# A change to a kernel

A Trainium2 kernel in raw Bass. Each change is traced through the code before it is run; then its result is given, and at the end why.

## The inputs

From the reference program:

~~~python
kernel_name = 'mk_gnn_resnorm_d4_gnn_r8_47b7a5'
~~~

The reference program's inputs, by name, type and shape:

~~~text
x: float32 [12500, 64]
src: int32 [412500]
dst: int32 [412500]
edge_attr_32: float32 [412500, 32]
edge_type_64: int32 [412500]
edge_weight1: float32 [412500, 1]
L0_gnn_basis: float32 [64, 64, 64]
L0_gnn_comp: float32 [64, 64]
L0_gnn_bias: float32 [64]
L0_gnn_res_w: float32 [64, 64]
L0_gnn_res_b: float32 [64]
L0_gnn_gamma: float32 [64]
L0_gnn_beta: float32 [64]
L1_gnn_W1: float32 [64, 128]
L1_gnn_b1: float32 [128]
L1_gnn_W2: float32 [128, 64]
L1_gnn_b2: float32 [64]
L2_gnn_mW1: float32 [160, 128]
L2_gnn_mb1: float32 [128]
L2_gnn_mW2: float32 [128, 64]
L2_gnn_mb2: float32 [64]
L2_gnn_uW1: float32 [128, 128]
L2_gnn_ub1: float32 [128]
L2_gnn_uW2: float32 [128, 64]
L2_gnn_ub2: float32 [64]
~~~

## The kernel

This version passes the check below. Parts that the changes do not touch are left out, as marked.

~~~python
import numpy as np
import concourse.bass as bass
from concourse import mybir
from contextlib import ExitStack
F32 = mybir.dt.float32
I32 = mybir.dt.int32
BF16 = mybir.dt.bfloat16
ALU = mybir.AluOpType
ACT = mybir.ActivationFunctionType
AX = mybir.AxisListType
N = 12500
E = 412500
P = 128
NT = 98
NP = NT * P
LAST = N - (NT - 1) * P
K = 24
KB = 26
EB = K * P
NB = 135
# ... lines 21 to 28 left out
KA = 25
NA = -(-E // (P * KA))
LA = -(-E // P) - (NA - 1) * KA
# ... lines 32 to 34 left out
W = 5
# ... lines 36 to 45 left out
def build(nc, x, xT, meta, metaA, dstp, d0, d0s, jrow, half, dstr, wgt, efT, base, basa, ident, iota, basis, compT, l0v, res_wT,
          W1, l1b1, W2, l1b2, mW1, mb1, mW2, mb2, uW1, ub1, uW2, ub2, out):
    ctx = ExitStack()
    with ctx:
# ... lines 50 to 76 left out
        acc = sb("acc", [P, ACCW])
# ... lines 78 to 82 left out
        G = [big[:, j * KB * P:(j + 1) * KB * P] for j in range(2)]
        OH = [big[:, (j + 2) * KB * P:(j + 3) * KB * P] for j in range(2)]
# ... lines 85 to 87 left out
        PT_ = ctx.enter_context(nc.psum_tensor("ps", [P, 4096], F32))
        PS = [PT_[:, 512 * i:512 * (i + 1)] for i in range(8)]
# ... lines 90 to 93 left out
        def bc_f(v, t=NT, f=64):
            return v.unsqueeze(2).to_broadcast([P, t, f])
        def bc_t(v, t, f):
            return v.unsqueeze(1).to_broadcast([P, t, f])
# ... lines 98 to 130 left out
        def at(b, n):
            return type(b) is int and b == n
        def reg(e, v):
            return v if type(v) is int else e.snap(v)
# ... lines 135 to 144 left out
        def ytab(sm, block, s):
# ... lines 146 to 202 left out
            def _(e):
                link = chain(e, sm["sp"])
                flags = chain(e, sm["fl"])
                outside = (lambda: nc.gpsimd.tensor_copy(da, di),
# ... lines 207 to 211 left out
                           lambda: nc.gpsimd.tensor_tensor(da, da, da, ALU.mult),
# ... lines 213 to 272 left out
            def _(e):
# ... lines 274 to 293 left out
                link(nc.vector.scalar_tensor_tensor(out=sa, in0=sa, scalar=1.0, in1=sb_, op0=ALU.add, op1=ALU.mult))
# ... lines 295 to 309 left out
                    e.dma_start(d, sr).then_inc(sm["v"], 16)
                for c in range(10):
                    if c < 8:
                        e.wait_ge(sm["we"], c + 1)
                        nc.scalar.activation(R3[0][:, :, 8 * c:8 * c + 8], wps(c), ACT.Copy).then_inc(sm["w0"], 1)
                    if 1 <= c < 9:
                        e.wait_ge(sm["w1"], c)
                        nc.scalar.activation(R3[1][:, :, 8 * c - 8:8 * c], Wt[c - 1], ACT.Copy).then_inc(sm["w2"], 1)
                    if c >= 2:
                        e.wait_ge(sm["w3"], c - 1)
                        nc.scalar.activation(R3[2][LO, :, 8 * c - 16:8 * c - 8], Wt[c - 2][LO], ACT.Copy).then_inc(sm["ws"], 1)
                evac(e, 1, "ca", lambda d, sr: nc.scalar.activation(d, sr, ACT.Copy), range(NT))
                e.wait_ge(sm["v"], 16 * len(loads))
        phase(["wq0", "wq1", "wq2", "wq3", "wc", "we", "l", "go", "v", "sl", "w0", "w1", "w2", "w3", "ws", "x0", "x1", "sp", "d", "fl", "fc", "fm", "m", "cv", "ca", "y0", "y1", "y2", "y3"], ytab)
        def typed_pass(sm, block, s):
            table = Yd.rearrange("n (r o) -> (n r) o", o=64)
            def loc(name, shape, dt=F32):
                return s.enter_context(nc.sbuf_tensor(name, shape, dt))
            gv = [big[:, KA * 65 * j:KA * 65 * (j + 1)].rearrange("p (k f) -> p k f", f=65) for j in range(2)]
            o0, o1 = KA * 130, KA * 130 + KA * P
            oh = big[:, o0:o1].rearrange("p (k n) -> p k n", n=P)
            aj = [Z[:, 0:HD].bitcast(BF16), big[:, o1:o1 + HD].bitcast(BF16)]
            aw = [a.rearrange("p (c k d) -> p c k d", c=NT, k=KA) for a in aj]
            ring = [loc(f"ring{j}", [P, RS], BF16) for j in range(2)]
            one = [ring[j][:, 0:GM * W * NT].rearrange("p (k v) -> p k v", v=W * NT) for j in range(2)]
            oex = [ring[j][:, GM * W * NT:GM * (W + 1) * NT].rearrange("p (k v) -> p k v", v=NT) for j in range(2)]
            olo = [ring[j][:, GM * (W + 1) * NT:RS].rearrange("p (k v) -> p k v", v=P) for j in range(2)]
            rl = [loc(f"rl{j}", [P, KA]) for j in range(2)]
            cl = [loc(f"cl{j}", [P, 2 * KA], I32) for j in range(2)]
            vw = [loc(f"vw{j}", [P, 2 * KA]) for j in range(2)]
            TL = -(-LA // 3)
            chunks = [slice(GC * g, GC * (g + 1) if g < GN - 1 else KA) for g in range(GN)]
            def copied(b, t):
                return 3 * b + t // 3 + 1
            ag = [PS[0][0:65, P * j:P * (j + 1)] for j in range(2)]
            pw = [PS[0][:, 2 * P + KA * j:2 * P + KA * (j + 1)] for j in range(2)]
            iof = PS[1][:, 0:W * NT]
            trip = [PT_[:, 1024 + 1536 * q:2560 + 1536 * q].rearrange("p (s x) -> p s x", s=3)[:, :, 0:W * NT].rearrange(
                "p s (d c) -> p c s d", c=NT) for q in range(2)]
            wgt_ = [mt[j][:, MA - KA:MA].bitcast(F32) for j in range(2)]
            def two(v):
                return v.rearrange("p (s k) -> p s k", k=KA)
            def sync(e):
                def load(b, j):
                    e.dma_start(mt[j][:, :], metaA[b]).then_inc(sm[f"m{j}"], 16)
                def store(b, j, i):
                    if at(b, NA - 1):
                        e.wait_ge(sm[f"av{(TL - 1) % 3}"], copied(b, TL - 1))
                    else:
                        e.wait_ge(sm[f"av{(TR - 1) % 3}"], reg(e, copied(b, TR - 1)))
                    e.dma_start(Aj[j][i], aj[j]).then_inc(sm[f"o{j}"], 16)
                def turn(b, j, i):
                    if type(b) is not int or b + 2 < NA:
                        b = reg(e, b)
                        e.wait_ge(sm["pw"], reg(e, b + 1))
                        load(b + 2, j)
                    store(b, j, i)
                load(0, 0)
                load(1, 1)
                short_blocks(e, turn, NA)
                for j in range(2):
                    e.wait_ge(sm[f"m{j}"], 16 * (NA // 2 + 1 - j))
                    e.wait_ge(sm[f"o{j}"], 16 * (NA // 2 + 2 - j))
            def gpsimd(e):
                def turn(b, j, i):
                    if not at(b, 0):
                        e.wait_ge(sm["pe"], reg(e, b))
                    e.wait_ge(sm["ix"], reg(e, b + 1))
                    e.sem_inc(sm["pool"], 1)
                    for k in range(LA if at(b, NA - 1) else KA):
                        e.indirect_dma_start(
                            gv[j][:, k, 0:64], None, table,
                            bass.IndirectOffsetOnAxis(ap=ix[j][:, k:k + 1], axis=0)).then_inc(sm[f"g{j}"], 16)
                short_blocks(e, turn, NA)
            def vector(e):
                for h in range(4):
                    n = min(P, W * NT - P * h)
                    nc.vector.tensor_scalar(iof[:, P * h:P * h + n], io[:, 0:n], float(P * h), None,
                                            ALU.add).then_inc(sm["io"], 1)
                nc.vector.memset(oex[1][:, GM - 1, :], 0.0).then_inc(sm["io"], 1)
# ... lines 390 to 399 stand in the diff
                    nc.vector.tensor_tensor(vw[j][:, KA:2 * KA], mt[j][:, 3 * KA + 1:4 * KA + 1], mt[j][:, 2 * KA:3 * KA],
                                            ALU.subtract)
                    nc.vector.tensor_tensor(rl[j][:, :], mt[j][:, 2 * KA:3 * KA], mt[j][:, 3 * KA:3 * KA + 1].to_broadcast([P, KA]),
                                            ALU.subtract).then_inc(sm["pr"], 1)
                    e.wait_ge(sm["pr"], n)
                    nc.vector.scalar_tensor_tensor(out=two(vw[j][:, :]), in0=two(vw[j][:, :]), scalar=float(NT),
                                                   in1=bc_t(cl[j][:, 0:KA], 2, KA), op0=ALU.mult,
                                                   op1=ALU.add).then_inc(sm["vw"], 1)
                def group(j, g, n):
                    r, k = g % 2, chunks[g]
                    m = k.stop - k.start
                    nc.vector.tensor_tensor(one[r][:, 0:m, :], bc_t(iof, m, W * NT), bc_f(vw[j][:, k], m, W * NT), ALU.is_equal)
                    nc.vector.tensor_tensor(oex[r][:, 0:m, :], bc_t(iof[:, 0:NT], m, NT),
                                            bc_f(vw[j][:, KA:2 * KA][:, k], m, NT), ALU.is_equal)
                    nc.vector.tensor_tensor(olo[r][:, 0:m, :], bc_t(iof[:, 0:P], m, P),
                                            bc_f(cl[j][:, KA:2 * KA][:, k], m, P), ALU.is_equal).then_inc(sm[f"gb{g}"], 1)
                def add(b, j):
                    at = e.value_load(basea[0:1, bass.ds(b, 1)], min_val=0, max_val=N)
                    dst = acc[0:65, bass.ds(at, P)]
# ... lines 419 to 454 stand in the diff
            def tensor(e):
                e.sem_inc(sm["pe"], 1)
# ... lines 457 to 462 stand in the diff
                        r = g % 2
                        q = 2 + 3 * ((j + t) % 2) + k % 3
                        if c == 0:
                            e.wait_ge(sm[f"gb{g}"], n)
                        if k % 3 == 0:
                            if t >= 2 or not first:
                                e.wait_ge(sm[f"av{(t - 2) % 3}"], done[(t - 2) // 3 + 1])
                        nc.tensor.matmul(PS[q][:, 0:W * NT], olo[r][:, c, :], one[r][:, c, :], start=True, stop=False)
                        pr, pc = (r, c - 1) if c else (1 - r, GC - 1 if g else GM - 1)
# ... lines 472 to 482 stand in the diff
                e.sem_inc(sm["o1"], 16)
                def turn(b, j, i):
                    done = [reg(e, 3 * b + h) for h in (1, 2, 3)]
                    e.wait_ge(sm[f"o{j}"], 16 * i + 16)
                    for t in range(TL if at(b, NA - 1) else TR):
                        e.wait_ge(sm[f"cm{t % 3}"], done[t // 3])
                        m = min(3, KA - 3 * t)
                        nc.scalar.activation(aw[j][:, :, 3 * t:3 * t + m, :], trip[(j + t) % 2][:, :, 0:m, :],
                                             ACT.Copy).then_inc(sm[f"av{t % 3}"], 1)
                short_blocks(e, turn, NA)
            choose(sm, block, {"sync": sync, "gpsimd": gpsimd, "vector": vector, "tensor": tensor, "scalar": scalar},
                   general(sm, table, True, False))
        def conv(table, tag, stores):
            def body(sm, block, s):
                wz = big[:, 0:NT * 96].bitcast(BF16).rearrange("p (t f) -> p t f", f=192)
                HB = HD + P - D
                b0 = NT * 96 + HB // 2
                buf = [big[:, NT * 96:b0].bitcast(BF16),
                       s.enter_context(nc.sbuf_tensor(f"cb{tag}0", [P, HB], BF16))[:, :],
                       s.enter_context(nc.sbuf_tensor(f"cb{tag}1", [P, HB], BF16))[:, :],
                       Z[:, 0:HB // 2].bitcast(BF16)]
                rest = [s.enter_context(nc.sbuf_tensor(f"cr{tag}{j}", [P, PT * 64], F32))[:, :].rearrange("p (t f) -> p t f", f=64)
                        for j in range(2)]
                tt = [s.enter_context(nc.sbuf_tensor(f"ct{tag}{j}", [P, 64], F32)) for j in range(2)]
                tp = [s.enter_context(nc.sbuf_tensor(f"cp{tag}{j}", [P, 192], BF16)) for j in range(2)]
                sel = [s.enter_context(nc.sbuf_tensor(f"cs{tag}{j}", [P, D], BF16)) for j in range(2)]
                pa = [PS[j][:, 0:192] for j in range(2)]
                pt = [PS[2 + j][0:64, 0:D] for j in range(2)]
                def load(e, h, b, j, i):
                    u = 2 * j + h
                    if type(b) is int:
                        e.wait_ge(sm["zf"], 3)
                    e.wait_ge(sm["fr"], 2 * b + (h + 1))
                    e.dma_start(buf[u][:, 0:HD], Aj[j][i][:, HD * h:HD * (h + 1)]).then_inc(sm[f"w{u}"], 16)
                def sync(e):
                    blocks(e, lambda b, j, i: load(e, 0, b, j, i), NA)
                def scalar(e):
                    def split():
                        for c in range(PC_N + 1):
                            if c < PC_N:
                                nc.scalar.activation(wz[:, PC[c], 0:64], z3[:, PC[c], :], ACT.Copy).then_inc(sm["s1"], 1)
                            if c:
                                e.wait_ge(sm["s2"], c)
                                nc.scalar.activation(wz[:, PC[c - 1], 64:128], rest[(c - 1) % 2], ACT.Copy).then_inc(sm["s3"], 1)
                        e.wait_ge(sm["s1"], PC_N)
                        e.wait_ge(stored, stores)
                        e.wait_ge(sm["zf"], 4)
                    blocks(e, lambda b, j, i: load(e, 1, b, j, i), NA, split)
                def vector(e):
                    e.sem_inc(sm["ce"], 16)
                    e.sem_inc(sm["ct"], 2)
                    for u in range(3):
                        nc.vector.memset(buf[u][:, HD:HB], 0.0).then_inc(sm["zf"], 1)
                    for c in range(PC_N + 1):
                        if c < PC_N:
                            e.wait_ge(sm["s1"], c + 1)
                            if c >= 2:
                                e.wait_ge(sm["s5"], c - 1)
                            nc.vector.tensor_tensor(rest[c % 2], z3[:, PC[c], :], wz[:, PC[c], 0:64],
                                                    ALU.subtract).then_inc(sm["s2"], 1)
                        if c:
                            e.wait_ge(sm["s3"], c)
                            nc.vector.tensor_tensor(wz[:, PC[c - 1], 128:192], rest[(c - 1) % 2], wz[:, PC[c - 1], 64:128],
                                                    ALU.subtract).then_inc(sm["s5"], 1)
                    e.wait_ge(sm["s2"], PC_N)
                    e.wait_ge(stored, stores)
                    nc.vector.memset(buf[3][:, HD:HB], 0.0).then_inc(sm["zf"], 1)
                    def add(b, j):
                        at = e.value_load(basea[0:1, bass.ds(b, 1)], min_val=0, max_val=N)
                        e.wait_ge(sm["tr"], b + 3)
                        e.wait_ge(sm["ct"], b + 2)
                        dst = acc[0:64, bass.ds(at, D)]
                        nc.vector.tensor_tensor(dst, dst, pt[j], ALU.add).then_inc(sm["ct"], 1)
                    def turn(b, j, i):
                        if type(b) is not int or b:
                            add(b - 1, 1 - j)
                        t, p = tt[j][0:D, :], tp[j][0:D, :]
                        e.wait_ge(sm["tr"], b + 1)
                        nc.vector.tensor_scalar(sel[j][0:D, :], io[0:D, 0:D], slot[0:D, bass.ds(b, 1)], None,
                                                ALU.is_equal).then_inc(sm["ce"], 1)
# ... lines 563 to 575 left out
                def tensor(e):
# ... lines 577 to 586 left out
                    def turn(b, j, i):
                        e.wait_ge(sm["ce"], 8 * b + 4)
                        for h in range(2):
                            e.wait_ge(sm[f"w{2 * j + h}"], 16 * i + 16)
                            for c in range(NT // 2):
                                t = NT // 2 * h + c
                                if type(b) is int and t % PT == 0:
# ... lines 594 to 597 left out
                            if h == 0 and (type(b) is not int or b):
# ... lines 599 to 617 left out
        def general(sm, table, typed, wide, stores=0):
# ... lines 619 to 695 left out
            def vector(e):
# ... lines 697 to 703 left out
                def f(b, k, c):
# ... lines 705 to 710 left out
                    if typed:
                        nc.vector.scalar_tensor_tensor(out=iS, in0=mI[:, 0:1], scalar=float(NR), in1=mI[:, 1:2],
                                                       op0=ALU.mult, op1=ALU.add)
# ... lines 714 to 719 left out
                    link(nc.vector.tensor_scalar(S, PS[0][:, 0:P], dF, None, ALU.is_equal))
                    link(nc.vector.tensor_tensor(tmp, S, LT, ALU.mult))
# ... lines 722 to 725 left out
                    link(nc.vector.tensor_tensor(oF, oF, cN, ALU.mult))
# ... lines 727 to 733 left out
                    elif typed:
                        nc.vector.tensor_scalar(msg[:, 0:64], msg[:, 0:64], wS, None, ALU.mult).then_inc(sm["sv"], 1)
# ... lines 736 to 748 left out
        def ln_vector(e, link, sm, src, d, sq, pre=None):
            def step(p):
                if p < NPC:
# ... lines 752 to 755 left out
                    nc.vector.scalar_tensor_tensor(out=d[:, c, :], in0=bc_f(st1[:, c], PT), scalar=-1.0 / 64,
                                                   in1=src[:, c, :], op0=ALU.mult, op1=ALU.add).then_inc(sm["ld"], 1)
# ... lines 758 to 760 left out
                if p == NPC:
                    nc.vector.tensor_scalar(st2[:, :], st2[:, :], 1.0 / 64, EPS, ALU.mult, ALU.add).then_inc(sm["v"], 1)
# ... lines 763 to 769 left out
        def dense0(sm, block, s):
# ... lines 771 to 782 left out
            def at(p):
                return -(-PT * (p + 1) // 4) - 1
# ... lines 785 to 795 left out
            def _(e):
                e.wait_ge(sm["w"], 16)
                e.wait_ge(sm["one"], 3)
                for g, (t0, n) in enumerate(GRP):
                    e.wait_ge(sm[f"x{g % 3}"], 16 * (g // 3 + 1))
                    if g >= 3:
                        e.wait_ge(sm["rl"], g - 2)
# ... lines 803 to 814 left out
            def _(e):
# ... lines 816 to 819 left out
                link(nc.vector.tensor_scalar(neg, bias, -1.0, None, ALU.mult))
                for g, (t0, n) in enumerate(GRP):
                    c = real(g)
                    e.wait_ge(sm["rl"], g + 1)
# ... lines 824 to 828 left out
                nc.vector.tensor_scalar(mean, mean, -1.0 / N, None, ALU.mult).then_inc(sm["bd"], 1)
                e.wait_ge(sm["bq"], NPC)
                link(nc.vector.tensor_reduce(var, sqs, AX.X, ALU.add))
                nc.vector.tensor_scalar(var, var, 1.0 / N, EPS, ALU.mult, ALU.add).then_inc(sm["v"], 1)
# ... lines 833 to 835 left out
                link(nc.vector.tensor_tensor(scl, var, gam, ALU.mult))
                nc.vector.scalar_tensor_tensor(out=sft, in0=mean, scalar=scl, in1=bet, op0=ALU.mult,
                                               op1=ALU.add).then_inc(sm["ss"], 1)
                step = ln_vector(e, link, sm, z3, d3, sq3)
                for g, (t0, n) in enumerate(GRP):
# ... lines 841 to 845 left out
                    for p in range(NPC):
                        if g == at(p):
# ... lines 848 to 856 left out
                link(nc.vector.tensor_tensor(dr, st2[:, :], dinv[:, :], ALU.mult))
                for p in range(NPC):
                    nc.vector.tensor_tensor(z3[:, PC[p], :], d3[:, PC[p], :], bc_f(dr[:, PC[p]], PT),
                                            ALU.mult).then_inc(sm["tv"], 1)
                for p in range(NPC):
                    nc.vector.tensor_tensor(x3[:, PC[p], :], d3[:, PC[p], :], bc_f(st2[:, PC[p]], PT), ALU.mult)
                nc.vector.memset(acc[0:64, NP:ACCW], 0.0)
            @block.scalar
            def _(e):
                e.wait_ge(sm["cv"], 64)
                for g, (t0, n) in enumerate(GRP):
# ... lines 868 to 870 left out
                    nc.scalar.activation(tr[:, g % 3, 0:n * P], PS[g % 3][0:64, 0:n * P], ACT.Relu,
                                         bias=resb).then_inc(sm["rl"], 1)
# ... lines 873 to 883 left out
                for g, (t0, n) in enumerate(GRP):
                    c = slice(t0 * P, (t0 + n) * P)
                    nc.scalar.activation(acc[0:64, c], acc[0:64, c], ACT.Identity, bias=sft, scale=scl).then_inc(sm["sc"], 1)
                    for p in range(NPC):
                        if g == min(at(p) + 3, NG - 1):
# ... lines 889 to 900 left out
        def to_acc(e, sm, F):
            for g, (t0, n) in enumerate(GRP):
# ... lines 903 to 907 left out
                last.then_inc(sm["at"], 1)
        def acc_copies(e, sm, F):
            for g, (t0, n) in enumerate(GRP):
                e.wait_ge(sm["at"], g + 1)
                nc.scalar.activation(acc[0:F, t0 * P:(t0 + n) * P], PS[6 + g % 2][0:F, 0:n * P],
                                     ACT.Copy).then_inc(sm["ac"], 1)
        def dense1(sm, block, s):
# ... lines 915 to 935 left out
            def _(e):
                e.wait_ge(sm["w"], 48)
                def first(g):
# ... lines 939 to 960 left out
                for g in range(NG + 2):
                    for d, f in enumerate((first, second, third)):
# ... lines 963 to 965 left out
            def _(e):
                link = chain(e, sm["a"])
                nc.vector.memset(wA[64:128, 0:128], 0.0).then_inc(sm["zw"], 1)
                link(nc.vector.tensor_tensor(d2, dinv[:, :], dinv[:, :], ALU.mult))
                for g, (t0, n) in enumerate(GRP):
                    e.wait_ge(sm["q"], g + 1)
                    r = PS[2 + g % 2][:, 0:n * 64].rearrange("p (t f) -> p t f", f=64)
                    nc.vector.tensor_tensor(z3[:, t0:t0 + n, :], r, bc_f(d2[:, t0:t0 + n], n, 64),
                                            ALU.mult).then_inc(sm["z"], 1)
# ... lines 975 to 987 left out
        def dense1b(sm, block, s):
# ... lines 989 to 1042 left out
            def _(e):
# ... lines 1044 to 1046 left out
                for g, (t0, n) in enumerate(GRP):
                    e.wait_ge(sm["pe"], g + 1)
                    a = PS[g % 2][:, 0:n * P].rearrange("p (t f) -> p t f", f=P)[:, :, 0:64]
                    nc.vector.tensor_tensor(z3[:, t0:t0 + n, :], a, bc_f(dinv[:, t0:t0 + n], n, 64),
                                            ALU.mult).then_inc(sm["ev"], 1)
# ... lines 1052 to 1060 left out
                for p in range(NPC):
                    nc.vector.tensor_tensor(x3[:, PC[p], :], z3[:, PC[p], :], bc_f(st2[:, PC[p]], PT),
                                            ALU.mult).then_inc(sm["tv"], 1)
                for g, (t0, n) in enumerate(GRP):
# ... lines 1065 to 1068 left out
                    nc.vector.tensor_tensor(pq[g % 3][:, 0:n, 128:256], b,
                                            bc_t(vec(V_MB1, 128), n, P), ALU.add).then_inc(sm["eq"], 1)
            @block.gpsimd
            def _(e):
                nc.gpsimd.tensor_tensor(x3, x3, bc_t(vec(V_B2), NT, 64), ALU.add).then_inc(sm["xb"], 1)
# ... lines 1074 to 1095 left out
        def wide(sm, block, s):
            HR, ST = 96, 3
            C = K // ST
            HK, NH, SW = K // 2, K * P // 2, C * P
            oh = [OH[j][:, 0:K * P // 2].bitcast(BF16).rearrange("p (k n) -> p k n", n=P) for j in range(2)]
            gv = [G[j][:, 0:K * P].rearrange("p (k n) -> p k n", n=P) for j in range(2)]
# ... lines 1102 to 1110 left out
            ag = PS[6][:, 0:3 * P]
            ioP, col, turned = PS[7][:, 0:P], PS[7][0:HR, P:P + 2], PS[6][:, 3 * P:4 * P]
            def sync(e):
# ... lines 1114 to 1120 left out
                def turn(b, j, i):
                    if type(b) is not int or b + 2 < NB:
                        e.wait_ge(sm["x2"], reg(e, b + 2))
# ... lines 1124 to 1132 left out
            def gpsimd(e):
                def turn(b, j, i):
                    if not at(b, 0):
                        e.wait_ge(sm["x2"], reg(e, b))
                    e.wait_ge(sm[f"m{j}"], 16 * i + 16)
                    e.sem_inc(sm["pool"], 1)
                    for k in range(KL if at(b, NB - 1) else K):
                        e.indirect_dma_start(gv[j][:, k, :], None, Pd,
# ... lines 1141 to 1143 left out
            def vector(e):
                e.sem_inc(sm["x2"], 1)
                nc.vector.tensor_copy(ioP, io[:, :]).then_inc(sm["io"], 1)
                def prep(j, loaded, n, row):
                    e.wait_ge(sm[f"m{j}"], loaded)
                    nc.vector.tensor_scalar(col, mt[j][0:HR, 3 * K:4 * K].rearrange("p (h k) -> p h k", h=2)[:, :, 0],
                                            pcol[0:HR, :], None, ALU.add)
                    nc.vector.tensor_tensor(rel[j][:, 0:K], mt[j][:, 2 * K:3 * K],
                                            mt[j][:, 3 * K:3 * K + 1].to_broadcast([P, K]), ALU.subtract).then_inc(sm["rel"], 1)
                    e.wait_ge(sm["rel"], n)
                    e.wait_ge(sm["dq"], row)
                    nc.vector.tensor_tensor(te[j][0:HR, :].rearrange("p (h n) -> p h n", h=2),
                                            dr[:, :].rearrange("p (h n) -> p h n", h=2),
                                            col.unsqueeze(2).to_broadcast([HR, 2, NH]), ALU.is_equal).then_inc(sm["ot"], 1)
                def targets(j):
                    nc.vector.tensor_tensor(oh[j], bc_t(ioP, K, P), bc_f(rel[j][:, 0:K], K, P),
                                            ALU.is_equal).then_inc(sm["oh"], 1)
# ... lines 1161 to 1170 left out
                def add_parts(b):
                    e.wait_ge(sm["ag"], b)
                    nc.vector.tensor_reduce(total[:, :], ag.rearrange("p (s f) -> p f s", s=3), AX.X,
                                            ALU.add).then_inc(sm["sm"], 1)
                def add(b, n):
                    at = e.value_load(basei[0:1, bass.ds(b, 1)], min_val=0, max_val=N)
                    e.wait_ge(sm["tr"], n)
                    dst = acc[:, bass.ds(at, P)]
                    nc.vector.tensor_tensor(dst, dst, turned, ALU.add).then_inc(sm["acc"], 1)
                def turn(b, j, i):
                    first, last, b = at(b, 0), at(b, NB - 1), reg(e, b)
                    n = reg(e, b + 1)
                    if not last:
                        prep(1 - j, 16 * (i + 1 + j), reg(e, b + 2), 16 * b + 32)
# ... lines 1185 to 1195 left out
                    if not first:
                        add_parts(b)
                    middle(1, n)
                    if not first:
# ... lines 1200 to 1204 left out
                    targets(1 - j)
                e.wait_ge(sm["io"], 1)
                prep(0, 16, 1, 16)
                targets(0)
# ... lines 1209 to 1211 left out
            def scalar(e):
                def load(b, j):
                    for h in range(2):
                        at = e.value_load(halfi[0:1, bass.ds(2 * b + h, 1)], min_val=0, max_val=N)
                        e.dma_start(qw[j][h][0:HR, :], Qd[bass.ds(at, HR), :]).then_inc(sm[f"f{j}"], 16)
# ... lines 1217 to 1222 left out
                def turn(b, j, i):
                    n = reg(e, b + 1)
                    high(0, n)
                    if at(b, NB - 1):
# ... lines 1227 to 1230 left out
                    high(2, reg(e, b + 2))
                    middle(1, n)
                    middle(2, n)
                    if type(b) is not int or b + 2 < NB:
# ... lines 1235 to 1238 left out
            def tensor(e):
# ... lines 1240 to 1245 left out
                def agg(j, q, chunks=K):
                    for c in range(C):
                        k = C * q + c
                        if k < chunks:
                            last = nc.tensor.matmul(ag, oh[j][:, k, :], parts[q][:, 3 * P * c:3 * P * (c + 1)],
                                                    start=(k == 0), stop=(k == chunks - 1))
                    if C * (q + 1) >= chunks:
                        last.then_inc(sm["ag"], 1)
# ... lines 1254 to 1256 left out
                def turn(b, j, i):
                    first, last, b = at(b, 0), at(b, NB - 1), reg(e, b)
                    nxt = 1 if at(b, NB - 2) else 0 if last else ST
                    n = reg(e, b + 1)
                    if not first:
                        turned_sum(b)
                    for q in range(1 if last else ST):
                        e.wait_ge(sm[f"o{q}"], n)
                        agg(j, q, KL if last else K)
                        if q == 0 and nxt:
                            e.wait_ge(sm[f"f{1 - j}"], 48 * (i + j) + 48)
                        if q < nxt:
# ... lines 1269 to 1278 left out
        def dense2(sm, block, s):
# ... lines 1280 to 1288 left out
            def at(p):
                return -(-PT * (p + 1) // 4) + 2
# ... lines 1291 to 1299 left out
            def _(e):
                e.wait_ge(sm["w"], 64)
                def first(g):
# ... lines 1303 to 1333 left out
                for g in range(NG + 3):
                    for d, f in enumerate((first, second, third, fourth)):
# ... lines 1336 to 1338 left out
            def _(e):
                for g, (t0, n) in enumerate(GRP):
# ... lines 1341 to 1343 left out
                    nc.gpsimd.tensor_tensor(c[:, 0:n, 64:128], bc_f(deg[:, t0:t0 + n], n, 64),
                                            bc_t(vec(V_MB2), n, 64), ALU.mult)
                    nc.gpsimd.tensor_copy(c[:, 0:n, 0:64], x3[:, t0:t0 + n, :])
                    nc.gpsimd.tensor_tensor(xu[:, t0:t0 + n, :], x3[:, t0:t0 + n, :], bc_t(vec(V_UB2), n, 64),
                                            ALU.add).then_inc(sm["cp"], 1)
            @block.vector
            def _(e):
# ... lines 1351 to 1365 left out
                for g in range(NG + 3):
# ... lines 1367 to 1370 left out
                    for p in range(NPC):
                        if g == at(p):
# ... lines 1373 to 1380 left out
                link(nc.vector.tensor_tensor(dr, st2[:, :], dg1, ALU.mult))
                link(nc.vector.tensor_tensor(st1[:, :], st1[:, :], dr, ALU.mult))
                link(nc.vector.tensor_tensor(st1[:, :], st1[:, :], dr, ALU.mult))
# ... lines 1384 to 1386 left out
                link(nc.vector.tensor_tensor(st2[:, :], st2[:, :], dr, ALU.mult))
                for p in range(NPC):
                    nc.vector.tensor_tensor(x3[:, PC[p], :], z3[:, PC[p], :], bc_f(st2[:, PC[p]], PT),
                                            ALU.mult).then_inc(sm["tv"], 1)
            @block.scalar
            def _(e):
# ... lines 1393 to 1406 left out
                for g in range(NG + 5):
# ... lines 1408 to 1411 left out
                    for p in range(NPC):
                        if g == at(p) + 2:
# ... lines 1414 to 1417 left out
        edge_phase(["m0", "m1", "o0", "o1", "ix", "pool", "mul", "pe", "io", "pw", "pr", "vw", "acc"] + [
            f"{n}{t}" for n, c in (("cm", 3), ("av", 3), ("gb", 4)) for t in range(c)], typed_pass, "g0", "g1")
        phase(["w", "x0", "x1", "x2", "one", "cv", "pe", "rl", "y", "bd", "bq", "ss", "sc", "at2", "zx", "d", "v", "r", "ld", "lq",
               "dg", "tv", "o", "at", "ac"], dense0)
# ... lines 1422 to 1426 left out
        edge_phase(["m0", "m1", "f0", "f1", "dq", "w", "io", "ot", "oh", "rel", "pool", "ag", "tr", "sm", "acc"] + [
# ... lines 1428 to 1501 left out
~~~

## The check

Each version is built for the chip and then run in the instruction-level simulator with its race detector on. The run must end, and the outputs must be finite and agree with the reference within bounds. A version can fail by a data race, a semaphore race, a deadlock, NaN or inf, wrong values, a read of memory that it has not written, or a refusal by the build. The simulator fills memory that was never written with NaN and refuses most reads of bytes that still belong to an earlier tile. The race detector takes semaphore waits and drains, with what follows from them, as order. Queue order serves between TensorE's matmuls and transposes, except in the row-tile case below; on another engine it does not order a compute instruction's write after an earlier compute instruction's read, whatever the distance. It also counts as data races, when nothing orders them, two engines on one PSUM bank and 32-partition quadrant, reads included; two matmuls from different row tiles of one tiling mode into one bank and quadrant; and two Pool instructions in which different Q7 cores both read or both write the same 16 partitions, the cores being counted from each operand's start partition. A wait on an engine's compute instruction covers its earlier compute instructions. Most reads of SBUF or PSUM bytes last written under another tensor's name are refused, padding included.

## Change 1, to the kernel above

~~~diff
--- before.py
+++ after.py
@@ -390,10 +390,11 @@
                 nc.vector.memset(olo[1][:, GM - 1, :], 0.0).then_inc(sm["io"], 1)
                 for j in range(2):
                     nc.vector.memset(gv[j][:, :, 64:65], 1.0).then_inc(sm["io"], 1)
-                def prep(b, j, loaded, n):
+                def indices(j, loaded):
                     e.wait_ge(sm[f"m{j}"], loaded)
                     nc.vector.scalar_tensor_tensor(out=ix[j][:, :], in0=mt[j][:, 0:KA], scalar=float(NR),
                                                    in1=mt[j][:, KA:2 * KA], op0=ALU.mult, op1=ALU.add).then_inc(sm["ix"], 1)
+                def prep(j, n):
                     nc.vector.tensor_scalar(cl[j][:, 0:KA], mt[j][:, 0:KA], 7, None, ALU.logical_shift_right)
                     nc.vector.tensor_scalar(cl[j][:, KA:2 * KA], mt[j][:, 0:KA], P - 1, None, ALU.bitwise_and)
                     nc.vector.tensor_tensor(vw[j][:, 0:KA], mt[j][:, 2 * KA:3 * KA], mt[j][:, 3 * KA:4 * KA], ALU.subtract)
@@ -419,36 +420,44 @@
                     nc.vector.tensor_tensor(dst, dst, ag[j], ALU.add).then_inc(sm["acc"], 1)
                 def weight(j):
                     nc.vector.tensor_copy(pw[j], wgt_[j]).then_inc(sm["pw"], 1)
+                def targets(j, n, kn):
+                    e.wait_ge(sm["pe"], n)
+                    nc.vector.tensor_tensor(oh[:, 0:kn, :], bc_t(iof[:, 0:P], kn, P), bc_f(rl[j][:, 0:kn], kn, P), ALU.is_equal)
                 def turn(b, j, i):
-                    first, last, b = at(b, 0), at(b, NA - 1), reg(e, b)
+                    first, last, more = at(b, 0), at(b, NA - 1), type(b) is not int or b + 2 < NA
+                    nxt = LA if at(b, NA - 2) else KA
+                    b = reg(e, b)
                     n, c0, c1, c2 = reg(e, b + 1), reg(e, 3 * b), reg(e, 3 * b + 1), reg(e, 3 * b + 2)
                     kn = LA if last else KA
+                    e.wait_ge(sm[f"g{j}"], 16 * KA * i + 16 * kn)
+                    nc.vector.tensor_tensor(gv[j][:, 0:kn, 0:64], gv[j][:, 0:kn, 0:64], bc_f(pw[j][:, 0:kn], kn, 64),
+                                            ALU.mult).then_inc(sm["mul"], 1)
+                    if more:
+                        indices(j, 16 * i + 32)
                     if not first:
                         e.wait_ge(sm["cm0"], c0)
                     e.wait_ge(sm["vw"], n)
                     group(j, 0, n)
                     if not first:
-                        e.wait_ge(sm["mul"], b)
-                    if not last:
-                        prep(b + 1, 1 - j, 16 * (i + 1 + j), reg(e, b + 2))
+                        add(b - 1, 1 - j)
                     e.wait_ge(sm["cm0"], c1)
                     group(j, 1, n)
-                    e.wait_ge(sm["pe"], n)
-                    nc.vector.tensor_tensor(oh[:, 0:kn, :], bc_t(iof[:, 0:P], kn, P), bc_f(rl[j][:, 0:kn], kn, P), ALU.is_equal)
                     e.wait_ge(sm["cm2"], c1)
                     group(j, 2, n)
-                    if not first:
-                        add(b - 1, 1 - j)
-                    if not last:
-                        weight(1 - j)
                     e.wait_ge(sm["cm1"], c2)
                     group(j, 3, n)
-                    e.wait_ge(sm[f"g{j}"], 16 * KA * i + 16 * kn)
-                    nc.vector.tensor_tensor(gv[j][:, 0:kn, 0:64], gv[j][:, 0:kn, 0:64], bc_f(pw[j][:, 0:kn], kn, 64),
-                                            ALU.mult).then_inc(sm["mul"], 1)
+                    if more:
+                        e.wait_ge(sm["gb3"], n)
+                        prep(j, reg(e, b + 3))
+                        weight(j)
+                    if not last:
+                        targets(1 - j, reg(e, b + 2), nxt)
                 e.wait_ge(sm["io"], 8)
-                prep(0, 0, 16, 1)
-                weight(0)
+                for j in range(2):
+                    indices(j, 16)
+                    prep(j, j + 1)
+                    weight(j)
+                targets(0, 1, KA)
                 short_blocks(e, turn, NA)
                 e.wait_ge(sm["pe"], NA + 1)
                 add(NA - 1, 0)
@@ -457,6 +466,11 @@
                 def turn(b, j, i):
                     first, last, b = at(b, 0), at(b, NA - 1), reg(e, b)
                     n, done = reg(e, b + 1), [reg(e, 3 * b + h) for h in range(4)]
+                    e.wait_ge(sm["mul"], n)
+                    kn = LA if last else KA
+                    for k in range(kn):
+                        mm = nc.tensor.matmul(ag[j], gv[j][:, k, :], oh[:, k, :], start=(k == 0), stop=(k == kn - 1))
+                    mm.then_inc(sm["pe"], 1)
                     for k in range(LA if last else KA):
                         g, t = min(k // GC, GN - 1), k // 3
                         c = k - GC * g
@@ -472,11 +486,6 @@
                         mm = nc.tensor.matmul(PS[q][:, 0:NT], olo[pr][:, pc, :], oex[pr][:, pc, :], start=False, stop=True)
                         if k % 3 == 2 or k == (LA if last else KA) - 1:
                             mm.then_inc(sm[f"cm{t % 3}"], 1)
-                    e.wait_ge(sm["mul"], n)
-                    kn = LA if last else KA
-                    for k in range(kn):
-                        mm = nc.tensor.matmul(ag[j], gv[j][:, k, :], oh[:, k, :], start=(k == 0), stop=(k == kn - 1))
-                    mm.then_inc(sm["pe"], 1)
                 short_blocks(e, turn, NA)
             def scalar(e):
                 e.sem_inc(sm["o0"], 16)
~~~

### Trace

1. The diff, hunk by hunk.
 - Hunk 1: old `prep(b, j, loaded, n)` becomes `indices(j, loaded)` (m wait, `ix[j]` write, `ix` increment) and `prep(j, n)` (`cl`, `vw`, `rl`, `pr`, `vw` semaphore).
 - Hunk 2, vector: a new `targets(j, n, kn)` holds the `pe` wait and the `oh` write. In `turn`, the multiply of `gv[j]` by `pw[j]` moves from the end to the start. `indices` for block b+2 follows it. `add(b - 1, 1 - j)` moves to just after `group(j, 0, n)`. `prep(j)`, `weight(j)` for b+2 and `targets(1 - j)` for b+1 close the turn. The `mul` wait goes. The prelude prepares blocks 0 and 1.
 - Hunks 3 and 4, tensor: the aggregation matmuls into `ag[j]` (bank 0), with their `mul` wait and `pe` increment, move from the end of the turn to its start.

2. Constants. NA = ceil(412500/3200) = 129. LA = 3223 − 128·25 = 23. TL = 8. `chunks` and the `cm`, `gb` counts are unchanged. `io` still reaches 4+1+1+2 = 8.

3. `ix` counts. The prelude brings `ix` to 2, and turn b brings it to b+3. Pool turn b waits for b+1, which is block b's own write. Can `indices(j, 16 * i + 32)` overwrite `ix[j]` while block b's gathers read it? It follows `e.wait_ge(sm[f"g{j}"], 16 * KA * i + 16 * kn)`, so those gathers have landed. For b = 0 the metadata wait is m0 ≥ 32, met by load(2,0); for b = 1 it is m1 ≥ 32, met by load(3,1).

4. `mt[j]` reuse. The sync engine waits `pw` ≥ b+1 before `load(b + 2, j)`. `weight` for block b is the (b+1)-th increment of `pw`, and it is the last reader of that metadata. At b = 0, `pw` = 1 comes after weight(0). At b = 2, `pw` = 3 comes from turn 0's `weight(0)`. The late reads are covered.

5. Can this loading deadlock? Vector turn b waits for load(b+2), which sits behind store(b−1) on sync. That store waits for the last `av` copy of block b−1. Tensor's conv matmuls of b−1 need only `gb` from turn b−1 and `av`; they precede tensor's turn b, and scalar needs older stores. No cycle appears. `targets` waits `pe` ≥ b+2, which is aggregation b, needing `mul` ≥ b+1 from the top of the same vector turn.

6. Same-engine vector hazards. Issue order alone does not make even VectorE's own read after write safe, per the Trainium skill's VectorE page. `pw[0]` is written by weight(0) and read by the first multiply: is there a wait between? The prelude's prep(1) waits `pr` ≥ 2, on an instruction after weight(0), so weight(0) is covered. `pw[1]` is covered by turn 0's cm0 ≥ 1, which needs gb0. In later turns `prep(j)` overwrites `cl`, `vw` and `rl` after `e.wait_ge(sm["gb3"], n)`, which covers all groups and the multiply. `rl` for `targets` is covered by the `pr` wait inside `prep`.

7. `oh` is a single buffer. `targets(1 - j, reg(e, b + 2), nxt)` waits `pe` ≥ b+2; `pe` starts at 1 by `e.sem_inc(sm["pe"], 1)`, so b+2 means aggregation b is complete. Aggregation b+1 waits `mul` ≥ b+2, and that multiply follows `targets` on the vector queue, so the wait covers the write. For b = 127, `nxt` = 23, matching tensor's `kn`. Block 127 arrives as an integer, so `at` sees it.

8. The rings. group 0 waits cm0 ≥ 3b, group 1 cm0 ≥ 3b+1, group 2 cm2 ≥ 3b+1 and group 3 cm1 ≥ 3b+2, all as before. Tensor's first conv matmul now runs after the aggregation, but each wait still names a conv trip. Nothing is lost here.

9. Bank 0. Its users are `ag = [PS[0][0:65, ...]]`, written by TensorE and read by `add`, and `pw = [PS[0][:, ...]]`, written by `weight` and read by the multiply. The Trainium skill's PSUM page makes a collision a matter of bank and quadrant, not address, and says the hardware does not arbitrate. So every VectorE use of bank 0 must be ordered against every aggregation.
 - Multiply b against aggregation b−1: turn b−1's `targets` waited `pe` ≥ b+1. Against aggregation b: that waits `mul` ≥ b+1. Ordered both ways.
 - `weight(j)` in turn b: it comes after cm1 ≥ 3b+2, a later tensor matmul than aggregation b, and matmuls complete in program order. Before aggregation b+1: that waits multiply b+1, later on the vector queue. Ordered.
 - `add(b - 1, 1 - j)` in turn b: aggregation b−1 is done by the `pe` ≥ b+1 wait. What about aggregation b?

10. Turn 1 by hand. Vector waits g1, runs multiply 1 and raises `mul` to 2. It then runs `indices(1, 32)`, waits cm0 ≥ 3 and `vw` ≥ 2, runs group(1,0), and reads `ag[0]` in `add(0, 0)`. Tensor turn 1 opens with `e.wait_ge(sm["mul"], n)` at n = 2, then 25 matmuls into `ag[1]`, partitions 0 to 64 of bank 0, and raises `pe` to 3. Its release is `mul` = 2, which precedes the add. Does any vector wait before the add need `pe` = 3 or a later tensor result? cm0 ≥ 3 is block 0's trip 6, before aggregation 1. cm0 ≥ 4, which would imply aggregation 1, is waited only after the add. `add` itself shows only the `value_load`, the slice and the tensor op, without a wait. Does tensor wait for `acc` or `gb0` before aggregation 1? Its printed lines wait `mul` alone, and gb0 only in the later k loop.

11. So `add(0, 0)` reading bank 0, quadrants 0 to 2, and aggregation 1 writing the same bank and quadrants are unordered. The distinct column ranges of `ag[0]` and `ag[1]` do not help. Formerly multiply b came last in the turn, after the add, so `mul` released aggregation b only afterwards; the move removes that order. The pattern repeats at a middle turn: at b = 64, `mul` = 65 releases aggregation 64, while add(63) precedes cm0 ≥ 193. At b = 128 add(127) is likewise exposed. The final add(128) waits `pe` ≥ 130 and is safe.

12. Remaining places. Consecutive adds to overlapping `acc` columns are separated by the cm waits: cm2 ≥ 3b+1 needs gb1, after the add. The `gv` ones column is untouched by the multiply. Operands and sizes stay as they were. The body of `short_blocks` is left out and is not needed for this finding.

13. Weighing. Counts, buffers and liveness close; one pair does not. The forecast is that the race detector reports VectorE's `add` against TensorE's aggregation on PSUM bank 0, first at turn 1, since no semaphore orders them on any schedule.

Verdict before the run: it fails with a data race (chance of passing: 5 in 100).

### Result

The version failed with a data race.

~~~text
PsumBankConflict: PSUM bank conflict (core 0): DVE READ(ps) and the earlier PE WRITE(ps) both use PSUM bank 0, partitions 0-31, and nothing orders them: the earlier instruction is PE instruction #2517 and engine DVE is only synchronized with PE instructions through #2492.
Prior Instruction I-7714 :  PE Matmult out=[dt.float32@ps_set+128:[[4096, 65], [1, 128]]] in=[dt.float32@big_set+6322:[[13312, 128], [1, 128]], dt.float32@big_set+3185:[[13312, 128], [1, 65]]] start_tensor_calc=False stop_tensor_calc=True tile_size=(128, 128) tile_position=(0, 0)  update:S[pe]++1
Current Instruction I-7287 : DVE TensorTensor out=[dt.float32@acc_set:R[DVE_tmp_7290][[12672, 65], [1, 128]]] in=[dt.float32@acc_set:R[DVE_tmp_7290][[12672, 65], [1, 128]], dt.float32@ps_set:[[4096, 65], [1, 128]]] op=AluOpType.add  update:S[acc]++1
~~~

## Trying a fix

Steps 9 to 11 found this fault. The current DVE `TensorTensor` I-7287 is `add` reading `ag[0]`; the prior I-7714, PE instruction #2517, closes an aggregation into `ag[1]` and raises `pe`. DVE is synchronized only through #2492. The add needs a wait covering the current aggregation; the existing cm0 wait supplies it.

~~~diff
--- before.py
+++ after.py
@@ -439,7 +439,7 @@
                     e.wait_ge(sm["vw"], n)
                     group(j, 0, n)
+                    e.wait_ge(sm["cm0"], c1)
                     if not first:
                         add(b - 1, 1 - j)
-                    e.wait_ge(sm["cm0"], c1)
                     group(j, 1, n)
                     e.wait_ge(sm["cm2"], c1)
~~~

cm0 ≥ 3b+1 is raised by block b's first trip, after aggregation b on the tensor queue, so it covers that aggregation before `add`. Aggregation b+1 waits for `mul` ≥ b+2, raised after the add. Later waits on cm2 and cm1 cover the add through gb1, keeping overlapping `acc` updates ordered. The cm0 wait needs only group 0, so no cycle or count changes. A fault hidden behind the early stop remains the main risk. Chance of passing: 88 in 100.

The patched version passed the check.

The pass confirms that the cm0 wait orders `add` against the current aggregation; the patched version was not run on a chip. This cures the fault, giving up the overlap of `add` with that aggregation and with block b's first trip. That this trip stays within group 0, and that the cm2 wait follows gb1, rest on `GC`, whose line is left out. The forecast's "needs only group 0" is false: that trip also follows the wait `e.wait_ge(sm["mul"], n)` and, in later blocks, an `av1` wait. These were met earlier or depend on older work, so no cycle results.

## Why change 1 failed

The check, like the Trainium skill's PSUM page, counts bank and quadrant, not address. Before the change the multiply stood last in the turn, after the add, so `mul` held aggregation b until the add had finished. A chip could be harmed: that page measures `PSUM_COLLISION`, status 1004, with colliding reads mostly wrong. Whether the two overlap in time here was not run.

The trace in hindsight. The forecast was right. Step 10 decided it, and step 11 named the pair in the message. Step 5 is false where it says that the conv matmuls of b−1 "need only" `gb` and `av`: they also stand behind aggregation b−1, which waits for `mul` ≥ b. The multiply at the top of vector turn b−1 raises that count, so its finding of no cycle stands.

The synchronization through #2492 goes beyond cm0 ≥ 3. It fits the `m1` wait in `indices(1, 32)`, since load(3,1) follows store(0), which waits for block 0's last copy.

The patched version keeps the early multiply, `indices`, the place of `weight(j)` and the `oh` order, so its pass agrees with what steps 3 to 7 conclude and with what step 9 says of `weight(j)`, under the checker. No second fault was named.

To carry over. When an instruction whose semaphore releases a matmul group is moved earlier in a turn, list every access of its engine that stood before it and now follows it. Check that each one that shares bytes with that group, or a PSUM bank and quadrant with it, still has an order against it; disjoint columns of one bank do not help.
